# A change to a kernel

A Trainium2 kernel in Tile for eight cores. Each change is traced through the code before it is run; then its result is given, and at the end why.

## The inputs

From the reference program:

~~~python
kernel_name = 'mk_adaln_d1_jaxref_r8_046fdc'
~~~

The reference program's inputs, by name, type and shape, before any split over the cores:

~~~text
L0_attn_hidden_states: bfloat16 [2, 512, 512]
L0_attn_w_qa: bfloat16 [512, 192]
L0_attn_g_qa: bfloat16 [192]
L0_attn_w_qb: bfloat16 [192, 6144]
L0_attn_w_kva: bfloat16 [512, 128]
L0_attn_g_kva: bfloat16 [64]
L0_attn_w_kvb: bfloat16 [64, 8192]
L0_attn_w_o: bfloat16 [4096, 512]
L0_ffn_lora_A: bfloat16 [8, 16, 512]
L0_ffn_lora_B: bfloat16 [8, 512, 16]
L0_ffn_W: bfloat16 [512, 512]
L0_ffn_bias: bfloat16 [512]
L0_ffn_lora_weights: bfloat16 [8]
L0_c: bfloat16 [2, 512]
L0_wmod: bfloat16 [512, 3072]
~~~

## The kernel

This version passes the check below.

~~~python
import numpy as np
import ml_dtypes
import concourse.bass as bass
import concourse.tile as tile
from concourse import mybir
from concourse.libnrt import (
    TRN2_NUM_CORES_PER_NODE,
    PhysicalAddress,
    get_dma_mask_from_physical,
    logical_to_physical_core_id,
)
BF = mybir.dt.bfloat16
F32 = mybir.dt.float32
AF = mybir.ActivationFunctionType
ALU = mybir.AluOpType
NODE = TRN2_NUM_CORES_PER_NODE
QK = 192
LN_EPS = 1e-5
RMS_EPS = 1e-6
def input_shard_spec():
    heads = ("core_b", "hbm")
    return {
        "L0_attn_hidden_states": ("core_a", heads, None),
        "L0_attn_w_qb": (None, heads),
        "L0_attn_w_kvb": (None, heads),
        "L0_attn_w_o": (heads, None),
        "L0_c": ("core_a", None),
    }
def _rope_tables():
    inv = 1.0 / 10000.0 ** (np.arange(0, 64, 2, dtype=np.float32) / 64.0)
    freqs = np.outer(np.arange(512, dtype=np.float32), inv).astype(np.float32)
    emb = np.concatenate([freqs, freqs], -1)
    cos = np.cos(emb)
    sin = np.sin(emb)
    sin[:, :32] *= -1.0
    return cos, sin
def _q_tables():
    cos, sin = _rope_tables()
    c2 = np.concatenate([cos.T, cos.T], 0)
    s2 = np.concatenate([sin.T, sin.T], 0)
    return np.concatenate([c2, s2], 1).astype(ml_dtypes.bfloat16)
def _k_tables():
    cos, sin = _rope_tables()
    return np.concatenate([cos, sin], 1).astype(np.float32)
def _bits(mask):
    return [e for e in range(16) if mask >> e & 1]
def _spread(src, dsts, per):
    taken, out = 0, []
    for d in dsts:
        mine = [e for e in _bits(get_dma_mask_from_physical(src, d)) if not taken >> e & 1][:per]
        assert len(mine) == per
        m = sum(1 << e for e in mine)
        taken |= m
        out.append(m)
    return out
def _chip(arm):
    base = arm.logical - arm.logical % 8
    phys = [logical_to_physical_core_id(lg % NODE, arm.node_id_4 & 1, trn_type="TRN2")
            for lg in range(base, base + 8)]
    return arm.logical % 8, phys
def _send(arm, phys, to, mask, src, dst, sem):
    return bass.RemoteDMATransfer(
        dma_engine_mask=mask, srcs=[src],
        dsts=[bass.Dst(dst, rid=arm.pa.rid, pnc=PhysicalAddress.from_phys(phys[to]).pnc, write_sem=sem)],
        alu_op=bass.HOSTGEN_ALU_COPY)
def kernel(tc, ins, outs):
    from contextlib import ExitStack
    with ExitStack() as st:
        _kernel(st, tc, ins, outs)
def _kernel(st, tc, ins, outs):
    nc = tc.nc
    ET = mybir.EngineType
    x_d = ins["L0_attn_hidden_states"]
    c_d = ins["L0_c"]
    wmod_d = ins["L0_wmod"]
    wqa_d = ins["L0_attn_w_qa"]
    wkva_d = ins["L0_attn_w_kva"]
    gqa_d = ins["L0_attn_g_qa"]
    gkva_d = ins["L0_attn_g_kva"]
    wqb_d = ins["L0_attn_w_qb"]
    wkvb_d = ins["L0_attn_w_kvb"]
    wo_d = ins["L0_attn_w_o"]
    la_d = ins["L0_ffn_lora_A"]
    lb_d = ins["L0_ffn_lora_B"]
    fw_d = ins["L0_ffn_W"]
    fb_d = ins["L0_ffn_bias"]
    lw_d = ins["L0_ffn_lora_weights"]
    out_d = outs[0]
    qt_const = nc.inline_tensor(_q_tables(), name="qtab")
    kt_const = nc.inline_tensor(_k_tables(), name="ktab")
    sb = st.enter_context(tc.sbuf_pool(name="sb", bufs=1))
    psS = st.enter_context(tc.psum_pool(name="psS", bufs=2))
    psA = st.enter_context(tc.psum_pool(name="psA", bufs=2))
    psO = st.enter_context(tc.psum_pool(name="psO", bufs=2))
    def T(shape, dt, name):
        return sb.tile(shape, dt, name=name)
    def PS(dt=F32):
        return psS.tile([128, 1024 if dt == F32 else 2048], dt, name="ps_s", tag="s")
    def PA(dt=F32):
        return psA.tile([128, 512 if dt == F32 else 1024], dt, name="ps_a", tag="a")
    def PO(dt=F32):
        return psO.tile([128, 512 if dt == F32 else 1024], dt, name="ps_o", tag="o")
    x = T([128, 512], BF, "x")
    cT = T([128, 4], BF, "cT")
    wmC = T([128, 4, 512], BF, "wmC")
    wmS = T([128, 4, 512], BF, "wmS")
    wmG = T([128, 4, 512], BF, "wmG")
    wmB = T([128, 4, 1536], BF, "wmB")
    wqa = T([128, 4, 192], BF, "wqa")
    wkva = T([128, 4, 128], BF, "wkva")
    wqb = T([96, 2, 8, 192], BF, "wqb")
    wkvb = T([128, 4, 256], BF, "wkvb")
    wo = T([128, 8, 512], BF, "wo")
    qtab = T([128, 2, 512], BF, "qtab")
    ktab = T([128, 128], F32, "ktab")
    gq_b = T([128, 192], BF, "gq_b")
    gk_b = T([128, 64], BF, "gk_b")
    lA = T([128, 512], BF, "lA")
    lB = [T([128, 8, 16], BF, "lB%d" % i) for i in range(4)]
    fW = T([128, 4, 512], BF, "fW")
    coef = T([128, 1], BF, "coef")
    fb = T([1, 512], BF, "fb")
    snd = T([128, 584], BF, "snd")
    kv = T([128, 4, 584], BF, "kv")
    recv = [T([128, 4, 256], BF, "recv%d" % i) for i in range(2)]
    fin = [T([128, 8, 256], BF, "fin%d" % i) for i in range(2)]
    part = [T([128, 4, 2, 128], BF, "part%d" % i) for i in range(2)]
    res = [T([128, 256], BF, "res%d" % i) for i in range(2)]
    cc = st.enter_context(tc.collective(
        replica_groups=[list(range(8))],
        shared_outs=[kv[:], recv[0][:], recv[1][:], fin[0][:], fin[1][:]], sems=5))
    st.enter_context(tc.manual_schedule(engines={ET.PE, ET.Activation, ET.DVE, ET.Pool, ET.SP}))
    nc.scalar.preload_act_table_set("natural_log_exp_and_others")
    nc.scalar.dma_start(out=cT[:], in_=c_d[0, :].rearrange("(p j) -> p j", p=128))
    wm_v = wmod_d[:, :].rearrange("(p j) f -> p j f", p=128)
    nc.sync.dma_start(out=x[:], in_=x_d[0, :, :])
    nc.sync.dma_start(out=wmS[:], in_=wm_v[:, :, 0:512])
    nc.sync.dma_start(out=wmC[:], in_=wm_v[:, :, 512:1024])
    nc.sync.dma_start(out=wqa[:], in_=wqa_d[:, :].rearrange("(p j) f -> p j f", p=128))
    nc.sync.dma_start(out=wkva[:], in_=wkva_d[:, :].rearrange("(p j) f -> p j f", p=128))
    nc.sync.dma_start(out=wqb[:], in_=wqb_d[:, :].rearrange("(k p) (h c) -> p k h c", p=96, h=8))
    for e in range(2):
        nc.sync.dma_start(out=wkvb[64 * e:64 * e + 64, :, :],
                          in_=wkvb_d[:, :].rearrange("l (r e c) -> e l r c", r=4, e=2)[e])
    nc.sync.dma_start(out=qtab[:], in_=qt_const[:, :].rearrange("p (a t) -> p a t", a=2))
    ident_t = T([128, 128], BF, "ident")
    ident = ident_t[:]
    ones = T([128, 128], BF, "ones")
    nc.vector.memset(ones[:], 1.0)
    nc.gpsimd.affine_select(out=ident, in_=ones[:], pattern=[[-1, 128]], base=0, channel_multiplier=1,
                            compare_op=ALU.is_equal, fill=0.0)
    pid = nc.gpsimd.partition_id()
    nc.gpsimd.dma_start(out=ktab[:], in_=kt_const[bass.ds((pid % 4) * 128, 128), :])
    nc.gpsimd.dma_start(out=gq_b[:], in_=gqa_d[:].partition_broadcast(128))
    nc.gpsimd.dma_start(out=gk_b[:], in_=gkva_d[:].partition_broadcast(128))
    nc.gpsimd.dma_start(out=coef[:], in_=lw_d[:].unsqueeze(1).to_broadcast([8, 16]))
    eps = T([128, 2], F32, "eps")
    nc.vector.memset(eps[:, 0:1], LN_EPS)
    nc.vector.memset(eps[:, 1:2], 1e-18)
    nc.vector.memset(snd[:], 1.0)
    sig = T([128, 4], F32, "sig")
    siluT = T([128, 4], BF, "siluT")
    nc.scalar.activation(sig[:], cT[:], AF.Exp, scale=-1.0)
    nc.vector.tensor_scalar(sig[:], sig[:], 1.0, None, ALU.add)
    nc.vector.reciprocal(sig[:], sig[:])
    silf = T([128, 4], F32, "silf")
    sil2 = T([128, 4, 2], BF, "sil2")
    nc.vector.tensor_tensor(silf[:], cT[:], sig[:], ALU.mult)
    nc.vector.tensor_copy(siluT[:], silf[:])
    nc.vector.tensor_copy(sil2[:, :, 0], siluT[:])
    nc.vector.tensor_tensor(sil2[:, :, 1], silf[:], siluT[:], ALU.subtract)
    def h4(ap):
        return ap.rearrange("p (h q) -> p q h", q=4)
    def modcols(ps, n, w):
        for kc in range(4):
            for j in range(4):
                nc.tensor.matmul(ps[:, n + kc:n + kc + 1], lhsT=w(j, kc), rhs=siluT[:, j:j + 1],
                                 start=(j == 0), stop=(j == 3))
    def gatecols(ps, n, w):
        for kc in range(4):
            for j in range(4):
                nc.tensor.matmul(ps[:, n + 2 * kc:n + 2 * kc + 2], lhsT=w(j, kc), rhs=sil2[:, j, :],
                                 start=(j == 0), stop=(j == 3))
    def lnstats(src, tag):
        s6 = T([128, 6], F32, "s6" + tag)
        mv = T([128, 2], F32, "mv" + tag)
        rs = T([128, 1], F32, "rs" + tag)
        nc.vector.bn_stats(s6[:], src)
        nc.vector.bn_aggr(mv[:], s6[:])
        nc.scalar.activation(rs[:], mv[:, 1:2], AF.Ln, bias=eps[:, 0:1])
        nc.scalar.activation(rs[:], rs[:], AF.Exp, scale=-0.5)
        return mv, rs
    mv, rs = lnstats(x[:], "1")
    xn = T([128, 512], BF, "xn")
    xnT = T([128, 4, 128], BF, "xnT")
    hT = T([128, 4, 128], BF, "hT")
    nc.vector.tensor_scalar(xn[:], x[:], mv[:, 0:1], rs[:, 0:1], ALU.subtract, ALU.mult)
    xps = PO(BF)
    for j in range(4):
        nc.tensor.transpose(xps[:, j * 128:(j + 1) * 128], h4(xn[:])[:, j, :], ident)
    nc.scalar.copy(xnT[:], xps[:, 0:512].rearrange("p (j t) -> p j t", j=4))
    ms = PO()
    modcols(ms, 0, lambda j, kc: h4(wmS[:, j, :])[:, kc, :])
    sa = T([128, 4], F32, "sa")
    ca1 = T([128, 4], F32, "ca1")
    nc.vector.tensor_copy(sa[:], ms[:, 0:4])
    mc = PA()
    modcols(mc, 0, lambda j, kc: h4(wmC[:, j, :])[:, kc, :])
    nc.vector.tensor_scalar(ca1[:], mc[:, 0:4], 1.0, None, ALU.add)
    for j in range(4):
        nc.vector.tensor_scalar(hT[:, j, :], xnT[:, j, :], ca1[:, j:j + 1], sa[:, j:j + 1], ALU.mult, ALU.add)
    def warm(n):
        w = PA()
        for _ in range(n):
            nc.tensor.matmul(w[:], lhsT=ident, rhs=xn[:], start=True, stop=True)
    z = PS()
    for j in range(4):
        nc.tensor.matmul(z[:, 0:192], lhsT=hT[:, j, :], rhs=wqa[:, j, :], start=(j == 0), stop=(j == 3))
    for j in range(4):
        nc.tensor.matmul(z[:, 192:256], lhsT=hT[:, j, :], rhs=wkva[:, j, 0:64], start=(j == 0), stop=(j == 3))
    z2 = PA()
    for j in range(4):
        nc.tensor.matmul(z2[:, 0:64], lhsT=hT[:, j, :], rhs=wkva[:, j, 64:128], start=(j == 0), stop=(j == 3))
    zq, zk, zr = z[:, 0:192], z[:, 192:256], z2[:, 0:64]
    ssq = T([128, 2], F32, "ssq")
    junk = T([128, 256], BF, "junk")
    rinv = T([128, 2], F32, "rinv")
    kin = T([128, 192], BF, "kin")
    qc = T([128, 192], BF, "qc")
    kr1 = T([128, 64], F32, "kr1")
    kr2 = T([128, 64], F32, "kr2")
    nc.scalar.activation(junk[:, 0:192], zq, AF.Square, scale=192.0 ** -0.5, accum_out=ssq[:, 0:1])
    nc.scalar.activation(junk[:, 192:256], zk, AF.Square, scale=64.0 ** -0.5, accum_out=ssq[:, 1:2])
    nc.vector.tensor_tensor(kr1[:], zr, ktab[:, 0:64], ALU.mult)
    nc.vector.tensor_tensor(kr2[:, 0:32], zr[:, 32:64], ktab[:, 64:96], ALU.mult)
    nc.vector.tensor_tensor(kr2[:, 32:64], zr[:, 0:32], ktab[:, 96:128], ALU.mult)
    nc.vector.tensor_tensor(kin[:, 64:128], kr1[:], kr2[:], ALU.add)
    nc.scalar.activation(rinv[:], ssq[:], AF.Ln, bias=eps[:, 1:2])
    nc.scalar.activation(rinv[:], rinv[:], AF.Exp, scale=0.5)
    nc.vector.tensor_scalar(rinv[:], rinv[:], RMS_EPS, None, ALU.add)
    nc.vector.reciprocal(rinv[:], rinv[:])
    nc.vector.scalar_tensor_tensor(
        kin[:].rearrange("p (a c) -> p a c", a=3)[:, 0:3:2, :], zk.unsqueeze(1).to_broadcast([128, 2, 64]),
        rinv[:, 1:2], gk_b[:].unsqueeze(1).to_broadcast([128, 2, 64]), ALU.mult, ALU.mult)
    nc.vector.scalar_tensor_tensor(qc[:], zq, rinv[:, 0:1], gq_b[:], ALU.mult, ALU.mult)
    wqT = T([128, 8, 2, 96], BF, "wqT")
    wkT = T([128, 8, 64], BF, "wkT")
    wvT = T([128, 8, 64], BF, "wvT")
    WA = T([96, 2, 8, 64], BF, "WA")
    WR = T([96, 2, 8, 64], BF, "WR")
    WB = T([96, 2, 8, 64], BF, "WB")
    for k in range(2):
        nc.gpsimd.tensor_copy(WR[:, k, :, :], wqb[:, k, :, 128:192])
        nc.gpsimd.tensor_copy(WB[:, k, :, 0:32], wqb[:, k, :, 160:192])
        nc.gpsimd.tensor_copy(WB[:, k, :, 32:64], wqb[:, k, :, 128:160])
    nc.gpsimd.tensor_copy(snd[:, 512:576], kin[:, 0:64])
    def wq_half(half):
        ps = PS(BF)
        pv = ps[:, 0:768].rearrange("p (h k c) -> p h k c", h=4, k=2)
        for h in range(4):
            for k in range(2):
                nc.tensor.transpose(pv[:, h, k, :], wqb[:, k, 4 * half + h, 0:128], ident[0:96, 0:96])
        return pv
    pv0 = wq_half(0)
    warm(2)
    tk = PO(BF)
    for e in range(2):
        nc.tensor.transpose(tk[:, e * 128:e * 128 + 128], kin[:, 64 - 64 * e:192 - 64 * e], ident)
    tq = PO(BF)
    for k in range(2):
        nc.tensor.transpose(tq[0:96, k * 128:(k + 1) * 128], qc[:, k * 96:(k + 1) * 96], ident)
    nc.scalar.copy(snd[:, 256:512], tk[:, 0:256])
    nc.vector.tensor_copy(snd[0:96, 0:256], tq[0:96, 0:256])
    for arm in tc.SwitchCoreId([ET.Pool], n=4 * NODE):
        rank, phys = _chip(arm)
        b0 = rank - rank % 4
        masks = _spread(phys[rank], phys[b0:b0 + 4], 4)
        cc.remote_dma_fused([_send(arm, phys, b0 + j, masks[j], snd[:], kv[:, rank % 4, :], cc.sems[0].sem)
                             for j in range(4)])
    cc.wait_inc(cc.sems[0], 16, acquire=[kv[:]])
    nc.gpsimd.memset(wo[0:1, 0, 0:2], 0.0)
    nc.sync.dma_start(out=wo[:], in_=wo_d[:, :].rearrange("(h p) f -> p h f", p=128))
    nc.sync.dma_start(out=wmG[:], in_=wm_v[:, :, 1024:1536])
    nc.sync.dma_start(out=wmB[:], in_=wm_v[:, :, 1536:3072])
    nc.sync.dma_start(out=fb[:], in_=fb_d[:].unsqueeze(0))
    nc.sync.dma_start(out=fW[:], in_=fw_d[:, :].rearrange("(c p) f -> p c f", p=128))
    for oc in range(4):
        nc.sync.dma_start(out=lB[oc][:], in_=lb_d[:, oc * 128:(oc + 1) * 128, :].rearrange("n p r -> p n r"))
    nc.sync.dma_start(out=lA[:], in_=la_d[:, :, :].rearrange("n r f -> (n r) f"))
    nc.vector.tensor_copy(wqT[:, 0:4, :, :], pv0)
    warm(1)
    pv1 = wq_half(1)
    ps = PO(BF)
    for r in range(4):
        nc.tensor.transpose(ps[:, r * 128:(r + 1) * 128], wkvb[:, r, 0:128], ident)
    nc.scalar.copy(wqT[:, 4:8, :, :], pv1)
    nc.vector.tensor_copy(wkT[:], ps[:, 0:512].rearrange("p (h l) -> p h l", h=8))
    mps = PS()
    for k in range(2):
        for h in range(8):
            nc.tensor.matmul(mps[0:96, k * 512 + (h ^ 1) * 64:k * 512 + (h ^ 1) * 64 + 64],
                             lhsT=wqT[:, h, k, :], rhs=wkT[:, h, :], start=True, stop=True)
    for k, cp in ((0, nc.vector.tensor_copy), (1, nc.scalar.copy)):
        cp(WA[:, k, :, :], mps[0:96, k * 512:(k + 1) * 512].rearrange("p (h c) -> p h c", h=8))
    ps = PO(BF)
    for r in range(4):
        nc.tensor.transpose(ps[:, r * 128:(r + 1) * 128], wkvb[:, r, 128:256], ident)
    nc.vector.tensor_copy(wvT[:], ps[:, 0:512].rearrange("p (h l) -> p h l", h=8))
    warm(3)
    Q = T([128, 8, 512], BF, "Q")
    O = T([128, 4, 8, 64], BF, "O")
    OT = T([128, 4, 512], BF, "OT")
    L = T([128, 8, 4], F32, "L")
    Wvo = T([128, 4, 512], BF, "Wvo")
    ga = T([128, 4], F32, "ga")
    Ps = {}
    def qcT(k):
        return kv[0:96, :, k * 128:(k + 1) * 128]
    def KT(h, kt):
        return kv[:, kt, 256 + 128 * (h % 2):384 + 128 * (h % 2)]
    def qproj(r):
        t1 = sb.tile([128, 512], BF, name="t1", tag="t1", bufs=2)
        t2 = sb.tile([128, 512], BF, name="t2", tag="t2", bufs=2)
        a, rr, b = PA(), PA(), PO()
        for dst, w in ((rr, WR), (b, WB), (a, WA)):
            for k in range(2):
                nc.tensor.matmul(dst[:], lhsT=w[:, k, 2 * r:2 * r + 2, :].rearrange("p h c -> p (h c)"), rhs=qcT(k),
                                 start=(k == 0), stop=(k == 1))
        nc.vector.tensor_tensor(t1[:], rr[:], qtab[:, 0, :], ALU.mult)
        nc.vector.tensor_tensor(t2[:], b[:], qtab[:, 1, :], ALU.mult)
        nc.scalar.copy(Q[64:128, 2 * r, :], a[64:128, :])
        nc.scalar.copy(Q[0:64, 2 * r + 1, :], a[0:64, :])
        nc.vector.tensor_tensor(Q[0:64, 2 * r, :], t1[0:64, :], t2[0:64, :], ALU.add)
        nc.vector.tensor_tensor(Q[64:128, 2 * r + 1, :], t1[64:128, :], t2[64:128, :], ALU.add)
    def S(h, half):
        if half == 0:
            Ps[h] = sb.tile([128, 4, 512], BF, name="P", tag="P", bufs=3)
        s = PS()
        for i in range(2):
            kt = 2 * half + i
            nc.tensor.matmul(s[:, i * 512:(i + 1) * 512], lhsT=KT(h, kt), rhs=Q[:, h, :], start=True, stop=True)
        nc.scalar.activation(Ps[h][:, 2 * half:2 * half + 2, :], s[:].rearrange("p (k t) -> p k t", k=2),
                             AF.Exp, scale=QK ** -0.5)
    def PV(h):
        P = Ps.pop(h)
        o = PO()
        ov = o[:, 0:260].rearrange("p (q f) -> p q f", q=4)
        for qt in range(4):
            for kt in range(4):
                nc.tensor.matmul(ov[:, qt, :], lhsT=P[:, kt, qt * 128:(qt + 1) * 128],
                                 rhs=kv[:, kt, 512:577], start=(kt == 0), stop=(kt == 3))
        nc.vector.reciprocal(L[:, h, :], ov[:, :, 64])
        nc.vector.tensor_tensor(O[:, :, h, :], ov[:, :, 0:64],
                                L[:, h, :].unsqueeze(2).to_broadcast([128, 4, 64]), ALU.mult)
    def otrans(r):
        ps = PO(BF)
        for qt in range(4):
            nc.tensor.transpose(ps[:, qt * 128:(qt + 1) * 128],
                                O[:, qt, 2 * r:2 * r + 2, :].rearrange("p e l -> p (e l)"), ident)
        nc.vector.tensor_copy(OT[:, r, :], ps[:, 0:512])
    def wvo(r):
        ps = PO()
        for e in range(2):
            nc.tensor.matmul(ps[64 * e:64 * e + 64, :], lhsT=wvT[:, 2 * r + e, :], rhs=wo[:, 2 * r + e, :],
                             start=True, stop=True)
        nc.vector.tensor_copy(Wvo[:, r, :], ps[:])
    def gatecol(ps, dst, tag):
        src_t = T([128, 4], F32, "gs" + tag)
        src = src_t[:]
        nc.vector.tensor_reduce(src, ps.rearrange("p (k c) -> p k c", c=2), mybir.AxisListType.X, ALU.add)
        sg = T([128, 4], F32, "sg" + tag)
        mg = T([128, 4], F32, "mg" + tag)
        nc.vector.tensor_scalar(sg[:], src, 0.0, 0.5, ALU.is_ge, ALU.subtract)
        nc.scalar.activation(mg[:], src, AF.Abs, scale=2.0)
        nc.vector.scalar_tensor_tensor(dst, mg[:], 0.5, sg[:], ALU.max, ALU.mult)
    def acc(ps, hc, rs):
        for r in rs:
            nc.tensor.matmul(ps[:, 0:512], lhsT=h4(Wvo[:, r, :])[:, hc, :], rhs=OT[:, r, :],
                             start=(r == 0), stop=(r == 3))
    def evac(ps, hc):
        dst = part[hc // 2][:, :, hc % 2, :]
        src = ps[:, 0:512].rearrange("p (j t) -> p j t", j=4)
        if hc % 2 == 0:
            nc.scalar.mul(dst, src, ga[:, hc:hc + 1])
        else:
            nc.vector.tensor_scalar(dst, src, ga[:, hc:hc + 1], None, ALU.mult)
    cb1 = T([128, 4], F32, "cb1")
    gb = T([128, 4], F32, "gb")
    cs = T([128, 4, 2], BF, "cs")
    fbz = T([128, 4, 2], BF, "fbz")
    crow = T([2, 512], BF, "crow")
    rsum = T([2, 128], BF, "rsum")
    sel = T([2, 128], BF, "sel")
    zo = T([128, 2], BF, "zo")
    dg = T([128, 4, 128], BF, "dg")
    BT = T([128, 512], BF, "BT")
    W2u = T([128, 4, 512], BF, "W2u")
    W2 = T([128, 4, 512], BF, "W2")
    coef2 = T([128, 1], F32, "coef2")
    nc.gpsimd.memset(fbz[:], 0.0)
    nc.gpsimd.memset(sel[:], 0.0)
    nc.gpsimd.memset(sel[0:1, :], 1.0)
    nc.gpsimd.memset(zo[:, 0:1], 0.0)
    nc.gpsimd.memset(zo[:, 1:2], 1.0)
    def mod_ga():
        g = PO()
        gatecols(g, 0, lambda j, kc: h4(wmG[:, j, :])[:, kc, :])
        gatecol(g[:, 0:8], ga[:], "a")
    def mod_gb():
        g = PO()
        gatecols(g, 0, lambda j, kc: wmB[:, j, 1024 + kc * 128:1152 + kc * 128])
        gatecol(g[:, 0:8], gb[:], "b")
        for oc in range(4):
            nc.gpsimd.tensor_scalar(dg[:, oc, :], ident, gb[:, oc:oc + 1], None, ALU.mult)
    def mod_sb():
        m = PO()
        modcols(m, 0, lambda j, kc: h4(wmB[:, j, 0:512])[:, kc, :])
        for oc in range(4):
            nc.tensor.matmul(m[:, 4 + oc:5 + oc], lhsT=fb[0:1, oc * 128:(oc + 1) * 128], rhs=ones[0:1, 0:1],
                             start=True, stop=True)
        nc.vector.tensor_copy(cs[:, :, 0], m[:, 0:4])
        nc.vector.tensor_copy(fbz[:, :, 0], m[:, 4:8])
    def mod_cb():
        m = PO()
        modcols(m, 0, lambda j, kc: h4(wmB[:, j, 512:1024])[:, kc, :])
        nc.vector.tensor_scalar(cb1[:], m[:, 0:4], 1.0, None, ALU.add)
        nc.vector.tensor_scalar(cs[:, :, 1], cb1[:], -1.0 / 512, None, ALU.mult)
        nc.vector.tensor_scalar(coef2[:], coef[:], 2.0, None, ALU.mult)
    def w_bt():
        ps = PO()
        for oc in range(4):
            nc.tensor.matmul(ps[:, oc * 128:(oc + 1) * 128], lhsT=lB[oc][:].rearrange("p n r -> p (n r)"),
                             rhs=dg[:, oc, :], start=True, stop=True)
        nc.vector.tensor_scalar(BT[:], ps[:], coef2[:, 0:1], None, ALU.mult)
    def w_eff(kc):
        ps = PO()
        nc.tensor.matmul(ps[:], lhsT=h4(lA[:])[:, kc, :], rhs=BT[:], start=True, stop=False)
        for oc in range(4):
            nc.tensor.matmul(ps[:, oc * 128:(oc + 1) * 128], lhsT=h4(fW[:, oc, :])[:, kc, :],
                             rhs=dg[:, oc, :], start=False, stop=(oc == 3))
        (nc.scalar.copy if kc == 1 else nc.vector.tensor_copy)(W2u[:, kc, :], ps[:])
        nc.vector.tensor_scalar(W2[:, kc, :], W2u[:, kc, :], cb1[:, kc:kc + 1], None, ALU.mult)
    def w_rows():
        ps = PO()
        for kc in range(4):
            nc.tensor.matmul(ps[0:2, :], lhsT=cs[:, kc, :], rhs=W2u[:, kc, :], start=(kc == 0), stop=False)
        for oc in range(4):
            nc.tensor.matmul(ps[0:2, oc * 128:(oc + 1) * 128], lhsT=fbz[:, oc, :], rhs=dg[:, oc, :],
                             start=False, stop=(oc == 3))
        nc.vector.tensor_copy(crow[:], ps[0:2, :])
    qproj(0)
    qproj(1)
    S(0, 0)
    S(0, 1)
    qproj(2)
    S(1, 0)
    PV(0)
    S(1, 1)
    wvo(0)
    qproj(3)
    S(2, 0)
    PV(1)
    mod_ga()
    S(2, 1)
    wvo(1)
    otrans(0)
    S(3, 0)
    PV(2)
    mod_gb()
    S(3, 1)
    wvo(2)
    S(4, 0)
    PV(3)
    mod_sb()
    S(4, 1)
    wvo(3)
    otrans(1)
    S(5, 0)
    PV(4)
    mod_cb()
    S(5, 1)
    w_bt()
    S(6, 0)
    PV(5)
    S(6, 1)
    w_eff(0)
    otrans(2)
    S(7, 0)
    PV(6)
    S(7, 1)
    a01 = [PA(), PA()]
    for hc in range(2):
        acc(a01[hc], hc, range(3))
    a23 = [PS(), None]
    acc(a23[0], 2, range(3))
    PV(7)
    a23[1] = PS()
    acc(a23[1], 3, range(2))
    LO, HI = 1e-30, 1e30
    lc = T([128, 32], F32, "lc")
    bad = T([128, 32], BF, "bad")
    flag = T([1, 1], mybir.dt.int32, "flag")
    Lf = L[:].rearrange("p h q -> p (h q)")
    nc.vector.tensor_scalar(lc[:], Lf, LO, HI, ALU.max, ALU.min)
    nc.vector.tensor_tensor(bad[:], lc[:], Lf, ALU.not_equal)
    otrans(3)
    acc(a23[1], 3, [2])
    bps = PO()
    nc.tensor.matmul(bps[0:1, 0:32], lhsT=ones[:, 0:1], rhs=bad[:], start=True, stop=True)
    nc.vector.tensor_reduce(flag[:], bps[0:1, 0:32], mybir.AxisListType.X, ALU.max)
    for hc in range(4):
        acc((a01 + a23)[hc], hc, [3])
        evac((a01 + a23)[hc], hc)
    redo = nc.values_load(flag[0:1, 0:1], engines=[ET.PE, ET.Activation, ET.DVE, ET.Pool, ET.SP],
                          skip_runtime_bounds_check_because="only compared with zero")
    Pf = T([128, 512], BF, "Pf")
    PfT = T([128, 4, 128], BF, "PfT")
    nmx = T([128, 1], F32, "nmx")
    li = T([128, 1], F32, "li")
    with tc.If(redo != 0, preferred_fallthrough_block=False):
        with tc.For_i(0, 4, 1, hint_engines=()) as r:
            with tc.For_i(0, 4, 1, hint_engines=()) as qt:
                for e in range(2):
                    s = PO()
                    off = 256 + 128 * e
                    nc.tensor.matmul(s[:, 0:512],
                                     lhsT=Q[:].rearrange("p h t -> p (h t)")[:, bass.ds(r * 1024 + qt * 128 + e * 512, 128)],
                                     rhs=kv[:, :, off:off + 128], start=True, stop=True)
                    nc.vector.tensor_reduce(nmx[:], s[:, 0:512], mybir.AxisListType.X, ALU.max)
                    nc.vector.tensor_scalar(nmx[:], nmx[:], -QK ** -0.5, None, ALU.mult)
                    nc.scalar.activation(Pf[:], s[:, 0:512], AF.Exp, scale=QK ** -0.5, bias=nmx[:, 0:1])
                    tp = PO(BF)
                    for kt in range(4):
                        nc.tensor.transpose(tp[:, kt * 128:(kt + 1) * 128], Pf[:, kt * 128:(kt + 1) * 128], ident)
                    nc.vector.tensor_copy(PfT[:], tp[:, 0:512].rearrange("p (k q) -> p k q", k=4))
                    o = PO()
                    for kt in range(4):
                        nc.tensor.matmul(o[:, 0:65], lhsT=PfT[:, kt, :], rhs=kv[:, kt, 512:577],
                                         start=(kt == 0), stop=(kt == 3))
                    nc.vector.reciprocal(li[:], o[:, 64:65])
                    nc.vector.tensor_scalar(
                        O[:].rearrange("p q h l -> p (q h l)")[:, bass.ds(qt * 512 + r * 128 + e * 64, 64)],
                        o[:, 0:64], li[:, 0:1], None, ALU.mult)
        for r in range(4):
            otrans(r)
        for hc in range(4):
            p = PS()
            acc(p, hc, range(4))
            evac(p, hc)
    for arm in tc.SwitchCoreId([ET.Pool], n=4 * NODE):
        rank, phys = _chip(arm)
        b0 = rank - rank % 4
        masks = _spread(phys[rank], phys[b0:b0 + 4], 4)
        for half in range(2):
            cc.remote_dma_fused([_send(arm, phys, b0 + j, masks[j], part[half][:, j, :, :],
                                       recv[half][:, rank % 4, :], cc.sems[1 + half].sem)
                                 for j in range(4)])
    w_eff(1)
    w_eff(2)
    w_eff(3)
    w_rows()
    x2T = [T([128, 2, 128], BF, "x2T%d" % i) for i in range(2)]
    x2 = T([128, 512], F32, "x2")
    for half in range(2):
        xs = PA()
        for j in range(2):
            nc.tensor.matmul(xs[:, j * 128:(j + 1) * 128], lhsT=h4(x[:])[:, 2 * half + j, :], rhs=ident,
                             start=(j == 0), stop=False)
        cc.wait_inc(cc.sems[1 + half], 16, acquire=[recv[half][:]])
        for s in range(4):
            nc.tensor.matmul(xs[:, 0:256], lhsT=ident, rhs=recv[half][:, s, :], start=False, stop=(s == 3))
        cp = nc.scalar.copy if half == 0 else nc.vector.tensor_copy
        cp(x2T[half][:], xs[:, 0:256].rearrange("p (j t) -> p j t", j=2))
    x2r = PS()
    x2v = PO()
    y = PS()
    for j in range(4):
        nc.tensor.matmul(h4(x2r[:, 0:512])[:, j, :], lhsT=x2T[j // 2][:, j % 2, :], rhs=ident,
                         start=(j == 0), stop=(j == 3))
    rp = PA()
    for j in range(4):
        nc.tensor.matmul(rp[0:2, 0:128], lhsT=zo[:], rhs=x2T[j // 2][:, j % 2, :], start=(j == 0), stop=(j == 3))
    nc.scalar.copy(rsum[:], rp[0:2, 0:128])
    mv2, rs2 = lnstats(x2r[:, 0:512], "2")
    nc.tensor.matmul(x2v[:], lhsT=sel[:], rhs=crow[:], start=True, stop=False)
    for j in range(4):
        nc.tensor.matmul(h4(x2v[:])[:, j, :], lhsT=x2T[j // 2][:, j % 2, :], rhs=ident,
                         start=False, stop=(j == 3))
    nc.scalar.copy(x2[:], x2v[:])
    for half in range(2):
        yh = y[:, half * 512:half * 512 + 256]
        for j in range(4):
            nc.tensor.matmul(yh, lhsT=x2T[j // 2][:, j % 2, :],
                             rhs=W2[:, j, half * 256:(half + 1) * 256], start=(j == 0), stop=False)
        nc.tensor.matmul(yh, lhsT=rsum[:], rhs=crow[:, half * 256:(half + 1) * 256], start=False, stop=True)
    for half in range(2):
        nc.vector.scalar_tensor_tensor(res[half][:], y[:, half * 512:half * 512 + 256], rs2[:, 0:1],
                                       x2[:, half * 256:(half + 1) * 256], ALU.mult, ALU.add)
    for arm in tc.SwitchCoreId([ET.Pool, ET.SP], n=4 * NODE):
        rank, phys = _chip(arm)
        mask = get_dma_mask_from_physical(phys[rank], phys[0])
        mask = sum(1 << e for e in _bits(mask)[:8])
        for half in range(2):
            cc.remote_dma_fused([_send(arm, phys, 0, mask, res[half][:], fin[half][:, rank, :],
                                       cc.sems[3 + half].sem)])
        if rank == 0:
            for half in range(2):
                cc.wait_inc(cc.sems[3 + half], 64, acquire=[fin[half][:]])
                nc.sync.dma_start(
                    out=out_d[:, :, half * 256:(half + 1) * 256].rearrange("b (t p) f -> p (b t) f", p=128),
                    in_=fin[half][:])
~~~

## The check

Each version is built for the chip and then run in the instruction-level simulator with its race detector on. The run must end, and the outputs must be finite and agree with the reference within bounds. A version can fail by a data race, a semaphore race, a deadlock, NaN or inf, wrong values, a read of memory that it has not written, or a refusal by the build. The simulator fills memory that was never written with NaN and refuses most reads of bytes that still belong to an earlier tile. Tile gives a tile its slot at its first write; tiles of one tag take their slots in the order in which the code first writes them, while other ready work may be reordered; a deadlock over slots is found when the kernel is built.

## Change 1, to the kernel above

~~~diff
--- before.py
+++ after.py
@@ -120,15 +120,17 @@
     fW = T([128, 4, 512], BF, "fW")
     coef = T([128, 1], BF, "coef")
     fb = T([1, 512], BF, "fb")
-    snd = T([128, 584], BF, "snd")
-    kv = T([128, 4, 584], BF, "kv")
+    sndq = T([96, 256], BF, "sndq")
+    sndk = T([128, 328], BF, "sndk")
+    qv = T([96, 4, 256], BF, "qv")
+    kv = T([128, 4, 328], BF, "kv")
     recv = [T([128, 4, 256], BF, "recv%d" % i) for i in range(2)]
     fin = [T([128, 8, 256], BF, "fin%d" % i) for i in range(2)]
     part = [T([128, 4, 2, 128], BF, "part%d" % i) for i in range(2)]
     res = [T([128, 256], BF, "res%d" % i) for i in range(2)]
     cc = st.enter_context(tc.collective(
         replica_groups=[list(range(8))],
-        shared_outs=[kv[:], recv[0][:], recv[1][:], fin[0][:], fin[1][:]], sems=5))
+        shared_outs=[qv[:], kv[:], recv[0][:], recv[1][:], fin[0][:], fin[1][:]], sems=6))
     st.enter_context(tc.manual_schedule(engines={ET.PE, ET.Activation, ET.DVE, ET.Pool, ET.SP}))
     nc.scalar.preload_act_table_set("natural_log_exp_and_others")
     nc.scalar.dma_start(out=cT[:], in_=c_d[0, :].rearrange("(p j) -> p j", p=128))
@@ -157,7 +159,7 @@
     eps = T([128, 2], F32, "eps")
     nc.vector.memset(eps[:, 0:1], LN_EPS)
     nc.vector.memset(eps[:, 1:2], 1e-18)
-    nc.vector.memset(snd[:], 1.0)
+    nc.vector.memset(sndk[:], 1.0)
     sig = T([128, 4], F32, "sig")
     siluT = T([128, 4], BF, "siluT")
     nc.scalar.activation(sig[:], cT[:], AF.Exp, scale=-1.0)
@@ -190,37 +192,40 @@
         nc.scalar.activation(rs[:], mv[:, 1:2], AF.Ln, bias=eps[:, 0:1])
         nc.scalar.activation(rs[:], rs[:], AF.Exp, scale=-0.5)
         return mv, rs
+    ms = PO()
+    modcols(ms, 0, lambda j, kc: h4(wmS[:, j, :])[:, kc, :])
     mv, rs = lnstats(x[:], "1")
     xn = T([128, 512], BF, "xn")
     xnT = T([128, 4, 128], BF, "xnT")
     hT = T([128, 4, 128], BF, "hT")
+    sa = T([128, 4], F32, "sa")
+    ca1 = T([128, 4], F32, "ca1")
     nc.vector.tensor_scalar(xn[:], x[:], mv[:, 0:1], rs[:, 0:1], ALU.subtract, ALU.mult)
+    nc.vector.tensor_copy(sa[:], ms[:, 0:4])
     xps = PO(BF)
     for j in range(4):
         nc.tensor.transpose(xps[:, j * 128:(j + 1) * 128], h4(xn[:])[:, j, :], ident)
     nc.scalar.copy(xnT[:], xps[:, 0:512].rearrange("p (j t) -> p j t", j=4))
-    ms = PO()
-    modcols(ms, 0, lambda j, kc: h4(wmS[:, j, :])[:, kc, :])
-    sa = T([128, 4], F32, "sa")
-    ca1 = T([128, 4], F32, "ca1")
-    nc.vector.tensor_copy(sa[:], ms[:, 0:4])
     mc = PA()
     modcols(mc, 0, lambda j, kc: h4(wmC[:, j, :])[:, kc, :])
     nc.vector.tensor_scalar(ca1[:], mc[:, 0:4], 1.0, None, ALU.add)
     for j in range(4):
-        nc.vector.tensor_scalar(hT[:, j, :], xnT[:, j, :], ca1[:, j:j + 1], sa[:, j:j + 1], ALU.mult, ALU.add)
+        if j % 2 == 0:
+            nc.vector.tensor_scalar(hT[:, j, :], xnT[:, j, :], ca1[:, j:j + 1], sa[:, j:j + 1], ALU.mult, ALU.add)
+        else:
+            nc.scalar.activation(hT[:, j, :], xnT[:, j, :], AF.Identity, scale=ca1[:, j:j + 1], bias=sa[:, j:j + 1])
     def warm(n):
-        w = PA()
+        w = PO()
         for _ in range(n):
             nc.tensor.matmul(w[:], lhsT=ident, rhs=xn[:], start=True, stop=True)
-    z = PS()
+    z2 = PA()
+    z = PA()
+    for j in range(4):
+        nc.tensor.matmul(z2[:, 0:64], lhsT=hT[:, j, :], rhs=wkva[:, j, 64:128], start=(j == 0), stop=(j == 3))
     for j in range(4):
         nc.tensor.matmul(z[:, 0:192], lhsT=hT[:, j, :], rhs=wqa[:, j, :], start=(j == 0), stop=(j == 3))
     for j in range(4):
         nc.tensor.matmul(z[:, 192:256], lhsT=hT[:, j, :], rhs=wkva[:, j, 0:64], start=(j == 0), stop=(j == 3))
-    z2 = PA()
-    for j in range(4):
-        nc.tensor.matmul(z2[:, 0:64], lhsT=hT[:, j, :], rhs=wkva[:, j, 64:128], start=(j == 0), stop=(j == 3))
     zq, zk, zr = z[:, 0:192], z[:, 192:256], z2[:, 0:64]
     ssq = T([128, 2], F32, "ssq")
     junk = T([128, 256], BF, "junk")
@@ -229,6 +234,12 @@
     qc = T([128, 192], BF, "qc")
     kr1 = T([128, 64], F32, "kr1")
     kr2 = T([128, 64], F32, "kr2")
+    wqT = T([128, 8, 2, 96], BF, "wqT")
+    wkT = T([128, 8, 64], BF, "wkT")
+    wvT = T([128, 8, 64], BF, "wvT")
+    WA = T([96, 2, 8, 64], BF, "WA")
+    WR = T([96, 2, 8, 64], BF, "WR")
+    WB = T([96, 2, 8, 64], BF, "WB")
     nc.scalar.activation(junk[:, 0:192], zq, AF.Square, scale=192.0 ** -0.5, accum_out=ssq[:, 0:1])
     nc.scalar.activation(junk[:, 192:256], zk, AF.Square, scale=64.0 ** -0.5, accum_out=ssq[:, 1:2])
     nc.vector.tensor_tensor(kr1[:], zr, ktab[:, 0:64], ALU.mult)
@@ -239,45 +250,42 @@
     nc.scalar.activation(rinv[:], rinv[:], AF.Exp, scale=0.5)
     nc.vector.tensor_scalar(rinv[:], rinv[:], RMS_EPS, None, ALU.add)
     nc.vector.reciprocal(rinv[:], rinv[:])
+    nc.vector.scalar_tensor_tensor(qc[:], zq, rinv[:, 0:1], gq_b[:], ALU.mult, ALU.mult)
     nc.vector.scalar_tensor_tensor(
         kin[:].rearrange("p (a c) -> p a c", a=3)[:, 0:3:2, :], zk.unsqueeze(1).to_broadcast([128, 2, 64]),
         rinv[:, 1:2], gk_b[:].unsqueeze(1).to_broadcast([128, 2, 64]), ALU.mult, ALU.mult)
-    nc.vector.scalar_tensor_tensor(qc[:], zq, rinv[:, 0:1], gq_b[:], ALU.mult, ALU.mult)
-    wqT = T([128, 8, 2, 96], BF, "wqT")
-    wkT = T([128, 8, 64], BF, "wkT")
-    wvT = T([128, 8, 64], BF, "wvT")
-    WA = T([96, 2, 8, 64], BF, "WA")
-    WR = T([96, 2, 8, 64], BF, "WR")
-    WB = T([96, 2, 8, 64], BF, "WB")
     for k in range(2):
         nc.gpsimd.tensor_copy(WR[:, k, :, :], wqb[:, k, :, 128:192])
         nc.gpsimd.tensor_copy(WB[:, k, :, 0:32], wqb[:, k, :, 160:192])
         nc.gpsimd.tensor_copy(WB[:, k, :, 32:64], wqb[:, k, :, 128:160])
-    nc.gpsimd.tensor_copy(snd[:, 512:576], kin[:, 0:64])
-    def wq_half(half):
+    for half in range(2):
         ps = PS(BF)
         pv = ps[:, 0:768].rearrange("p (h k c) -> p h k c", h=4, k=2)
         for h in range(4):
             for k in range(2):
                 nc.tensor.transpose(pv[:, h, k, :], wqb[:, k, 4 * half + h, 0:128], ident[0:96, 0:96])
-        return pv
-    pv0 = wq_half(0)
-    warm(2)
+        nc.scalar.copy(wqT[:, 4 * half:4 * half + 4, :, :], pv)
+    ps = PA(BF)
+    for r in range(4):
+        nc.tensor.transpose(ps[:, r * 128:(r + 1) * 128], wkvb[:, r, 0:128], ident)
+    nc.scalar.copy(wkT[:], ps[:, 0:512].rearrange("p (h l) -> p h l", h=8))
+    tq = PO(BF)
+    for k in range(2):
+        nc.tensor.transpose(tq[0:96, k * 128:(k + 1) * 128], qc[:, k * 96:(k + 1) * 96], ident)
     tk = PO(BF)
     for e in range(2):
         nc.tensor.transpose(tk[:, e * 128:e * 128 + 128], kin[:, 64 - 64 * e:192 - 64 * e], ident)
-    tq = PO(BF)
-    for k in range(2):
-        nc.tensor.transpose(tq[0:96, k * 128:(k + 1) * 128], qc[:, k * 96:(k + 1) * 96], ident)
-    nc.scalar.copy(snd[:, 256:512], tk[:, 0:256])
-    nc.vector.tensor_copy(snd[0:96, 0:256], tq[0:96, 0:256])
+    nc.vector.tensor_copy(sndq[:], tq[0:96, 0:256])
+    nc.vector.tensor_copy(sndk[:, 0:256], tk[:, 0:256])
+    nc.gpsimd.tensor_copy(sndk[:, 256:320], kin[:, 0:64])
     for arm in tc.SwitchCoreId([ET.Pool], n=4 * NODE):
         rank, phys = _chip(arm)
         b0 = rank - rank % 4
         masks = _spread(phys[rank], phys[b0:b0 + 4], 4)
-        cc.remote_dma_fused([_send(arm, phys, b0 + j, masks[j], snd[:], kv[:, rank % 4, :], cc.sems[0].sem)
-                             for j in range(4)])
-    cc.wait_inc(cc.sems[0], 16, acquire=[kv[:]])
+        for s, d, sem in ((sndq, qv, 5), (sndk, kv, 0)):
+            cc.remote_dma_fused([_send(arm, phys, b0 + j, masks[j], s[:], d[:, rank % 4, :], cc.sems[sem].sem)
+                                 for j in range(4)])
+    cc.wait_inc(cc.sems[5], 16, acquire=[qv[:]])
     nc.gpsimd.memset(wo[0:1, 0, 0:2], 0.0)
     nc.sync.dma_start(out=wo[:], in_=wo_d[:, :].rearrange("(h p) f -> p h f", p=128))
     nc.sync.dma_start(out=wmG[:], in_=wm_v[:, :, 1024:1536])
@@ -287,14 +295,6 @@
     for oc in range(4):
         nc.sync.dma_start(out=lB[oc][:], in_=lb_d[:, oc * 128:(oc + 1) * 128, :].rearrange("n p r -> p n r"))
     nc.sync.dma_start(out=lA[:], in_=la_d[:, :, :].rearrange("n r f -> (n r) f"))
-    nc.vector.tensor_copy(wqT[:, 0:4, :, :], pv0)
-    warm(1)
-    pv1 = wq_half(1)
-    ps = PO(BF)
-    for r in range(4):
-        nc.tensor.transpose(ps[:, r * 128:(r + 1) * 128], wkvb[:, r, 0:128], ident)
-    nc.scalar.copy(wqT[:, 4:8, :, :], pv1)
-    nc.vector.tensor_copy(wkT[:], ps[:, 0:512].rearrange("p (h l) -> p h l", h=8))
     mps = PS()
     for k in range(2):
         for h in range(8):
@@ -302,11 +302,11 @@
                              lhsT=wqT[:, h, k, :], rhs=wkT[:, h, :], start=True, stop=True)
     for k, cp in ((0, nc.vector.tensor_copy), (1, nc.scalar.copy)):
         cp(WA[:, k, :, :], mps[0:96, k * 512:(k + 1) * 512].rearrange("p (h c) -> p h c", h=8))
-    ps = PO(BF)
+    ps = PA(BF)
     for r in range(4):
         nc.tensor.transpose(ps[:, r * 128:(r + 1) * 128], wkvb[:, r, 128:256], ident)
     nc.vector.tensor_copy(wvT[:], ps[:, 0:512].rearrange("p (h l) -> p h l", h=8))
-    warm(3)
+    warm(2)
     Q = T([128, 8, 512], BF, "Q")
     O = T([128, 4, 8, 64], BF, "O")
     OT = T([128, 4, 512], BF, "OT")
@@ -315,9 +315,9 @@
     ga = T([128, 4], F32, "ga")
     Ps = {}
     def qcT(k):
-        return kv[0:96, :, k * 128:(k + 1) * 128]
+        return qv[:, :, k * 128:(k + 1) * 128]
     def KT(h, kt):
-        return kv[:, kt, 256 + 128 * (h % 2):384 + 128 * (h % 2)]
+        return kv[:, kt, 128 * (h % 2):128 + 128 * (h % 2)]
     def qproj(r):
         t1 = sb.tile([128, 512], BF, name="t1", tag="t1", bufs=2)
         t2 = sb.tile([128, 512], BF, name="t2", tag="t2", bufs=2)
@@ -348,7 +348,7 @@
         for qt in range(4):
             for kt in range(4):
                 nc.tensor.matmul(ov[:, qt, :], lhsT=P[:, kt, qt * 128:(qt + 1) * 128],
-                                 rhs=kv[:, kt, 512:577], start=(kt == 0), stop=(kt == 3))
+                                 rhs=kv[:, kt, 256:321], start=(kt == 0), stop=(kt == 3))
         nc.vector.reciprocal(L[:, h, :], ov[:, :, 64])
         nc.vector.tensor_tensor(O[:, :, h, :], ov[:, :, 0:64],
                                 L[:, h, :].unsqueeze(2).to_broadcast([128, 4, 64]), ALU.mult)
@@ -432,13 +432,15 @@
             nc.tensor.matmul(ps[:, oc * 128:(oc + 1) * 128], lhsT=lB[oc][:].rearrange("p n r -> p (n r)"),
                              rhs=dg[:, oc, :], start=True, stop=True)
         nc.vector.tensor_scalar(BT[:], ps[:], coef2[:, 0:1], None, ALU.mult)
-    def w_eff(kc):
-        ps = PO()
+    def w_eff(kc, pool=PO):
+        ps = pool()
         nc.tensor.matmul(ps[:], lhsT=h4(lA[:])[:, kc, :], rhs=BT[:], start=True, stop=False)
         for oc in range(4):
             nc.tensor.matmul(ps[:, oc * 128:(oc + 1) * 128], lhsT=h4(fW[:, oc, :])[:, kc, :],
                              rhs=dg[:, oc, :], start=False, stop=(oc == 3))
-        (nc.scalar.copy if kc == 1 else nc.vector.tensor_copy)(W2u[:, kc, :], ps[:])
+        return ps
+    def w_eff_out(kc, ps):
+        (nc.scalar.copy if kc % 2 == 1 else nc.vector.tensor_copy)(W2u[:, kc, :], ps[:])
         nc.vector.tensor_scalar(W2[:, kc, :], W2u[:, kc, :], cb1[:, kc:kc + 1], None, ALU.mult)
     def w_rows():
         ps = PO()
@@ -450,6 +452,7 @@
         nc.vector.tensor_copy(crow[:], ps[0:2, :])
     qproj(0)
     qproj(1)
+    cc.wait_inc(cc.sems[0], 16, acquire=[kv[:]])
     S(0, 0)
     S(0, 1)
     qproj(2)
@@ -483,7 +486,7 @@
     S(6, 0)
     PV(5)
     S(6, 1)
-    w_eff(0)
+    w_eff_out(0, w_eff(0))
     otrans(2)
     S(7, 0)
     PV(6)
@@ -511,6 +514,8 @@
     for hc in range(4):
         acc((a01 + a23)[hc], hc, [3])
         evac((a01 + a23)[hc], hc)
+    w1 = w_eff(1, PA)
+    w2 = w_eff(2, PA)
     redo = nc.values_load(flag[0:1, 0:1], engines=[ET.PE, ET.Activation, ET.DVE, ET.Pool, ET.SP],
                           skip_runtime_bounds_check_because="only compared with zero")
     Pf = T([128, 512], BF, "Pf")
@@ -522,7 +527,7 @@
             with tc.For_i(0, 4, 1, hint_engines=()) as qt:
                 for e in range(2):
                     s = PO()
-                    off = 256 + 128 * e
+                    off = 128 * e
                     nc.tensor.matmul(s[:, 0:512],
                                      lhsT=Q[:].rearrange("p h t -> p (h t)")[:, bass.ds(r * 1024 + qt * 128 + e * 512, 128)],
                                      rhs=kv[:, :, off:off + 128], start=True, stop=True)
@@ -535,7 +540,7 @@
                     nc.vector.tensor_copy(PfT[:], tp[:, 0:512].rearrange("p (k q) -> p k q", k=4))
                     o = PO()
                     for kt in range(4):
-                        nc.tensor.matmul(o[:, 0:65], lhsT=PfT[:, kt, :], rhs=kv[:, kt, 512:577],
+                        nc.tensor.matmul(o[:, 0:65], lhsT=PfT[:, kt, :], rhs=kv[:, kt, 256:321],
                                          start=(kt == 0), stop=(kt == 3))
                     nc.vector.reciprocal(li[:], o[:, 64:65])
                     nc.vector.tensor_scalar(
@@ -555,46 +560,52 @@
             cc.remote_dma_fused([_send(arm, phys, b0 + j, masks[j], part[half][:, j, :, :],
                                        recv[half][:, rank % 4, :], cc.sems[1 + half].sem)
                                  for j in range(4)])
-    w_eff(1)
-    w_eff(2)
-    w_eff(3)
+    w_eff_out(1, w1)
+    w_eff_out(2, w2)
+    w_eff_out(3, w_eff(3))
     w_rows()
     x2T = [T([128, 2, 128], BF, "x2T%d" % i) for i in range(2)]
     x2 = T([128, 512], F32, "x2")
+    s6 = T([128, 2, 6], F32, "s6b")
+    mv2 = T([128, 2], F32, "mv2")
+    rs2 = T([128, 1], F32, "rs2")
+    x2v = PO()
+    nc.tensor.matmul(x2v[:], lhsT=sel[:], rhs=crow[:], start=True, stop=False)
+    xs = [PA(), PA()]
     for half in range(2):
-        xs = PA()
         for j in range(2):
-            nc.tensor.matmul(xs[:, j * 128:(j + 1) * 128], lhsT=h4(x[:])[:, 2 * half + j, :], rhs=ident,
+            nc.tensor.matmul(xs[half][:, j * 128:(j + 1) * 128], lhsT=h4(x[:])[:, 2 * half + j, :], rhs=ident,
                              start=(j == 0), stop=False)
+    x2r = PS()
+    rp = PO()
+    for half in range(2):
         cc.wait_inc(cc.sems[1 + half], 16, acquire=[recv[half][:]])
         for s in range(4):
-            nc.tensor.matmul(xs[:, 0:256], lhsT=ident, rhs=recv[half][:, s, :], start=False, stop=(s == 3))
+            nc.tensor.matmul(xs[half][:, 0:256], lhsT=ident, rhs=recv[half][:, s, :], start=False, stop=(s == 3))
         cp = nc.scalar.copy if half == 0 else nc.vector.tensor_copy
-        cp(x2T[half][:], xs[:, 0:256].rearrange("p (j t) -> p j t", j=2))
-    x2r = PS()
-    x2v = PO()
-    y = PS()
-    for j in range(4):
-        nc.tensor.matmul(h4(x2r[:, 0:512])[:, j, :], lhsT=x2T[j // 2][:, j % 2, :], rhs=ident,
-                         start=(j == 0), stop=(j == 3))
-    rp = PA()
+        cp(x2T[half][:], xs[half][:, 0:256].rearrange("p (j t) -> p j t", j=2))
+    for half in range(2):
+        for j in range(2):
+            nc.tensor.matmul(x2r[:, half * 512 + j * 128:half * 512 + j * 128 + 128], lhsT=x2T[half][:, j, :],
+                             rhs=ident, start=(j == 0), stop=(j == 1))
+        nc.vector.bn_stats(s6[:, half, :], x2r[:, half * 512:half * 512 + 256])
     for j in range(4):
         nc.tensor.matmul(rp[0:2, 0:128], lhsT=zo[:], rhs=x2T[j // 2][:, j % 2, :], start=(j == 0), stop=(j == 3))
     nc.scalar.copy(rsum[:], rp[0:2, 0:128])
-    mv2, rs2 = lnstats(x2r[:, 0:512], "2")
-    nc.tensor.matmul(x2v[:], lhsT=sel[:], rhs=crow[:], start=True, stop=False)
+    nc.vector.bn_aggr(mv2[:], s6[:])
+    nc.scalar.activation(rs2[:], mv2[:, 1:2], AF.Ln, bias=eps[:, 0:1])
+    nc.scalar.activation(rs2[:], rs2[:], AF.Exp, scale=-0.5)
     for j in range(4):
         nc.tensor.matmul(h4(x2v[:])[:, j, :], lhsT=x2T[j // 2][:, j % 2, :], rhs=ident,
                          start=False, stop=(j == 3))
     nc.scalar.copy(x2[:], x2v[:])
     for half in range(2):
-        yh = y[:, half * 512:half * 512 + 256]
+        y = PA()
         for j in range(4):
-            nc.tensor.matmul(yh, lhsT=x2T[j // 2][:, j % 2, :],
+            nc.tensor.matmul(y[:, 0:256], lhsT=x2T[j // 2][:, j % 2, :],
                              rhs=W2[:, j, half * 256:(half + 1) * 256], start=(j == 0), stop=False)
-        nc.tensor.matmul(yh, lhsT=rsum[:], rhs=crow[:, half * 256:(half + 1) * 256], start=False, stop=True)
-    for half in range(2):
-        nc.vector.scalar_tensor_tensor(res[half][:], y[:, half * 512:half * 512 + 256], rs2[:, 0:1],
+        nc.tensor.matmul(y[:, 0:256], lhsT=rsum[:], rhs=crow[:, half * 256:(half + 1) * 256], start=False, stop=True)
+        nc.vector.scalar_tensor_tensor(res[half][:], y[:, 0:256], rs2[:, 0:1],
                                        x2[:, half * 256:(half + 1) * 256], ALU.mult, ALU.add)
     for arm in tc.SwitchCoreId([ET.Pool, ET.SP], n=4 * NODE):
         rank, phys = _chip(arm)
~~~

### Trace

1. Hunks in order.
- Buffers: `snd`/`kv` become `sndq [96,256]`, `sndk [128,328]`, `qv [96,4,256]` and `kv [128,4,328]`. `sems` goes from 5 to 6, and the memset of ones moves to `sndk`.
- Front: `ms` (tag o) moves ahead of `xps`. Odd `hT` columns go to ScalarE. `warm` uses tag o. `z` moves from tag s to tag a, after `z2`.
- Middle: weight transposes move earlier and `wkvb` transposes use tag a. There are two sends, on sems 5 and 0, and `qcT`, `KT` and the PV slices are re-indexed. The `kv` wait comes after `qproj(1)`.
- `w_eff` is split; pieces 1 and 2 are written in tag a before the `If`.
- Tail: `x2v` opens early, both `xs` open together, `x2r` is split over two banks, statistics come in two chunks, and `y` uses tag a.

2. Do the new slices address the right bytes? `sndk[:, 0:256]` gets `tk`, where e=0 transposes `kin[:, 64:192]` and e=1 transposes `kin[:, 0:128]`. `KT` reads `128*(h%2)` onward, 0:128 or 128:256. `sndk[:, 256:320]` gets `kin[:, 0:64]`, and column 320 keeps 1.0 from `nc.vector.memset(sndk[:], 1.0)`. PV reads 256:321, which is 65 columns ending on that one. The fallback uses `off = 128 * e` and the same 256:321. Columns 321:328 are also ones, so the send reads no unwritten byte. `sndq` is filled whole by the copy of `tq[0:96, 0:256]`.

3. Does each receiver's count reach 16, and only by its own sends? Every sender gives each destination four mask bits, so four senders yield 4+4+4+4 = 16, the arithmetic that already holds for sems 1 and 2. `qv` uses sem 5 and `kv` sem 0; sems 3 and 4 stay with `fin`. Six semaphores give indices 0 to 5. No semaphore has two streams.

4. Is `kv` read before its wait? The PE reads of `qv` before it are in the `qproj(0)` and `qproj(1)` matmuls, whose rhs is `qcT(k)`, acquired on sem 5. `S(0, 0)` is the first reader of `kv` and follows `cc.wait_inc(cc.sems[0], 16, acquire=[kv[:]])`. On Pool only memsets of `fbz`, `sel` and `zo` sit between the waits, so no Pool work that a peer needs is held. Both sends are issued before either wait, so the cores cannot block each other.

5. Tag o at the front: `ms`, `xps`, `tq`, `tk`, `warm`. `ms` ends at the `sa` copy, which stands on DVE behind `xn` and before anything that needs `xps`. `xps` ends at the `xnT` copy. `tq` and `tk` take those slots, and end at the DVE copies into `sndq` and `sndk`. `warm(2)` then takes a free slot. No cycle.

6. Tag a at the front: `mc`, `z2`, `z`, then two transposed `ps`. `z` needs a slot that `mc` leaves after `ca1`; `ca1` precedes `hT`, which `z` needs anyway. The `wkT` transposes need `z2` released, which ends at the `kr2` operations. Those wait for `ktab` and `z2` only. The `wvT` tile needs `z` released after `qc` and `kin`; both precede it and depend on ScalarE's `rinv`, which stands ahead of the `wqT` copies. Closed.

7. Tag s: the two `half` tiles take both slots, and `mps` takes the first once ScalarE has copied `wqT`. Each transpose piece is 768 bf16 values, 1536 bytes, inside one bank.

8. Is `AF.Identity` with two pointer operands legal? The Trainium skill's ScalarE page gives `func(scale*in + bias)` with `[128,1]` pointers for both, and lists identity as filler in every table set. `sa` and `ca1` are float32 and written before. The formula equals the DVE multiply-add.

9. Could `w1` and `w2` wedge? They need the `a01` slots. The loop runs `acc` with r=3 and then `evac` for hc 0..3: hc 0 is read by ScalarE, hc 1 by DVE. Both evacuations precede `w_eff(1, PA)` and need nothing later on PE. Inside the `If`, only `PO` and `PS` are called, so holding both a slots across it starves nobody. `BT`, `dg`, `lA` and `fW` were used already by `w_eff(0)`. After the `If`, `w_eff_out(1, w1)` and `w_eff_out(2, w2)` free them for `xs`.

10. Tail, tag o: `w_eff(3)`, `w_rows`, `x2v`, `rp`. `x2v` takes the slot of `w_eff(3)` after its ScalarE copy. `rp` takes that of `w_rows` after `crow`, which `x2v`'s opening matmul already needs. `x2v` stays open while `rp` works in the other slot.

11. Do the open groups damage each other? `x2v`, `xs[0]`, `xs[1]`, `rp` and `x2r` lie in separate banks, and the PSUM page says a starting matmul clears bits over its own 2 KiB bank only. In `xs`, j=0 starts columns 0:128 and j=1 finds clear bits at 128:256 and overwrites; four receive matmuls then add. `x2r` half 0 uses columns 0:256, half 1 columns 512:768, which is the second bank. j=0 starts and j=1 overwrites clear bits.

12. Are the statistics the same? Each half holds 256 features; `s6 [128,2,6]` is written in both chunks before `bn_aggr`. Column order does not affect mean or variance, and the equal chunks combine to 512. A three-dimensional `bn_aggr` input is not described by the Trainium skill, but its innermost data is contiguous, 12 values, the same record form as one chunk repeated.

13. `y` for half 0 takes a slot of `xs` after its copy to `x2T`, which the first `y` matmul already reads; half 1 likewise. `x2` is copied before the residual add, and `rs2` after `bn_aggr`. `W2` for all four pieces is written by `w_eff_out` 0 to 3.

14. Space: 1168+4672 bytes becomes 512+656+2048+2624, equal at 5840; the statistics grow by 24 bytes.

15. No fault was found. The riskiest new access is the first read of `kv` in `S(0, 0)`, now apart from the first exchange; the moved `wait_inc` on sem 0 closes it. Residual doubt lies in the 96-partition remote transfer and the `w1`/`w2` tiles living across the `If`. The expectation is a pass.

Verdict before the run: it passes the check (chance of passing: 87 in 100).

### Result

The version passed the check.

## Why change 1 passed

A near version deadlocked:

~~~text
concourse.bass_interp.DeadlockException: Deadlock detected!
Tile ps_o_1922 (needed by I-1907, BassTileConditionalBlock from kernel.py::525) is waiting for a slot of tag 'o' of pool 'psO' (bufs=2); only 1 of that tag's slots is held (by ps_o_1884), but this control-flow block can't start until as many are free as its body uses.
If the tiles on a line above must be live at the same time, raise bufs= for their tag or give some of them another tag.
Core 0, ins I-2006, BassTileSwitchBlock from kernel.py::555 deadlocked waiting for instruction I-1999, InstActivation from kernel.py::384 to complete in instruction I-2006
[cut]
~~~

From that version to this one:

~~~diff
--- before.py
+++ after.py
@@ -515,5 +515,5 @@
         acc((a01 + a23)[hc], hc, [3])
         evac((a01 + a23)[hc], hc)
-    w1 = w_eff(1)
+    w1 = w_eff(1, PA)
     w2 = w_eff(2, PA)
     redo = nc.values_load(flag[0:1, 0:1], engines=[ET.PE, ET.Activation, ET.DVE, ET.Pool, ET.SP],
~~~

The easiest place to break is `w1 = w_eff(1, PA)`, written before `tc.If` and read only after it, by `w_eff_out(1, w1)`. Its slot therefore stays taken while the conditional block runs. The block's body calls `PO()` for `s`, `tp` and `o` and inside `otrans`, and `PS()` for `p`, but never `PA()`. So `w1` and `w2` in tag `a` take nothing from it.

The near version wrote `w1 = w_eff(1)`, whose default is `PO`. Its message says the block needs tag `o`, with `bufs=2` and one slot held by `ps_o_1884`, and that the block "can't start until as many are free as its body uses". `ps_o_1884` is `w1`: no other tag `o` tile is written before the block and read only after it, and the one line that differs moves `w1` out of that tag. Its release needs the reads after the block, and the block needs that slot: a cycle. The send of `part` (the switch block I-2006) then waits for I-1999, likely the `nc.scalar.mul` of `evac` inside the block.

The deciding rule comes from the message: a control-flow block starts only when as many slots of a tag are free as its body uses, where the body itself first writes all the tiles of that tag that it uses, as with tag `o` here. Tag `a` is free for `w1` and `w2` because both `evac` calls of `a01` stand before `w_eff(1, PA)`.

On a chip. No chip run of this version is shown, and a pass in the simulator leaves that open.

The trace in hindsight. Step 9 decided it: only `PO` and `PS` are called inside the block, so holding both `a` slots across it starves nothing. The near run supports this, though step 15 ranked the first `kv` read as riskier and left this as residual doubt.

Step 4 is false in "On Pool only memsets of `fbz`, `sel` and `zo` sit between the waits": `nc.gpsimd.memset(wo[0:1, 0, 0:2], 0.0)` stands there too. Its closing survives for another reason: `wait_inc` by default executes nothing and holds no engine.

The pass settles, for the simulator only, the doubts over the three-dimensional `bn_aggr` input and the 96-partition transfer; the slots of the tiles live across `tc.If` were settled when the kernel was built. Step 12 rested on a guess about `bn_aggr`.

To carry over. When a PSUM tile is written before a Tile conditional block and read after it, check that its tag leaves as many free slots as the block's body uses of that tag.
